# A change to a kernel

A Trainium2 kernel in Tile for eight cores. Each change is traced through the code before it is run; then its result is given, and at the end why.

## The reference

~~~python
import numpy as np
import jax
import jax.numpy as jnp
def _softmax(x, axis=-1):
    return jax.nn.softmax(x, axis=axis)
def _gelu(x):
    return jax.nn.gelu(x, approximate=True)
def _silu(x):
    return jax.nn.silu(x)
def _sigmoid(x):
    return jax.nn.sigmoid(x)
def _layernorm(x, axis=-1, eps=1e-05):
    m = jnp.mean(x, axis=axis, keepdims=True)
    v = jnp.var(x, axis=axis, keepdims=True)
    return (x - m) / jnp.sqrt(v + eps)
def _scatter_add(tgt, idx, src, axis=0):
    return tgt.at[idx].add(src)
def _segment_sum(src, seg, n):
    return jax.ops.segment_sum(src, seg, n)
kernel_name = 'mk_adaln_ffn_d1_seqx_r4_720240'
def setup_float32(seed: int=0):
    np.random.seed(seed)
    _w = jnp.asarray
    def _rec_inputs():
        import jax
        import jax.numpy as jnp
        _rk = jax.random.key(0)
        x = 7.22e-05 + 1 * jax.random.normal(jax.random.fold_in(_rk, 1), (8, 256, 512), jnp.float32)
        _lenS = 256 - jax.random.randint(jax.random.fold_in(_rk, 7), (8,), 0, max(1, 256 // 4) + 1, jnp.int32)
        _lenS2 = 256 - jax.random.randint(jax.random.fold_in(_rk, 8), (8,), 0, max(1, 256 // 4) + 1, jnp.int32)
        cond_2048 = jax.random.bernoulli(jax.random.fold_in(_rk, 11), 0.8975, (8, 512)).astype(jnp.float32)
        return (x, cond_2048)
    x, cond_2048 = _rec_inputs()
    def _L0_cond_setup():
        import jax, jax.numpy as jnp
        import numpy as np
        import math
        D_MODEL = 256
        NUM_HEAD = 16
        NEG_INF = -1e+30
        key = jax.random.key(0)
        k_x, k_m, k_q, k_k, k_v = jax.random.split(key, 5)
        B, C, T = (4, D_MODEL, 512)
        x = jax.random.normal(k_x, (B, C, T), dtype=jnp.float32)
        mask = (jax.random.uniform(k_m, (B, T)) < 0.9).astype(jnp.float32)
        limit = math.sqrt(6.0 / (C + C))
        Wq = jax.random.uniform(k_q, (C, C), minval=-limit, maxval=limit, dtype=jnp.float32)
        Wk = jax.random.uniform(k_k, (C, C), minval=-limit, maxval=limit, dtype=jnp.float32)
        Wv = jax.random.uniform(k_v, (C, C), minval=-limit, maxval=limit, dtype=jnp.float32)
        b = jnp.zeros((1,), dtype=jnp.float32)
        return {'x': x, 'mask': mask, 'Wq': Wq, 'Wk': Wk, 'Wv': Wv, 'b': b}
    _L0_cond_all = _L0_cond_setup()
    _L0_cond_in = {k: v for k, v in _L0_cond_all.items() if k in ('Wq', 'Wk', 'Wv', 'b')}
    del _L0_cond_all
    def _L0_ffn_setup():
        import jax, jax.numpy as jnp
        import numpy as np
        EPS = 1e-05
        def rms_norm(x):
            return x * jax.lax.rsqrt(jnp.mean(x * x, axis=-1, keepdims=True) + EPS)
        def act_quant(x):
            scale = 127.0 / jnp.clip(jnp.max(jnp.abs(x), axis=-1, keepdims=True), 1e-05)
            q = jnp.clip(jnp.round(x * scale), -128.0, 127.0) / scale
            return x + jax.lax.stop_gradient(q - x)
        def weight_quant(w):
            scale = 1.0 / jnp.clip(jnp.mean(jnp.abs(w)), 1e-05)
            q = jnp.clip(jnp.round(w * scale), -1.0, 1.0) / scale
            return w + jax.lax.stop_gradient(q - w)
        def bitlinear158(x, w, b):
            xq = act_quant(rms_norm(x))
            wq = weight_quant(w)
            return jnp.einsum('bsd,od->bso', xq, wq) + b
        def layer_norm(x, g, b):
            mu = jnp.mean(x, axis=-1, keepdims=True)
            var = jnp.mean((x - mu) ** 2, axis=-1, keepdims=True)
            return (x - mu) * jax.lax.rsqrt(var + EPS) * g + b
        key = jax.random.key(0)
        ks = jax.random.split(key, 3)
        d, inner = (512, 2048)
        x = jax.random.normal(ks[0], (4, 512, d), dtype=jnp.float32)
        w1 = jax.random.normal(ks[1], (inner, d), dtype=jnp.float32) * 0.02
        b1 = jnp.zeros((inner,), jnp.float32)
        ln_g = jnp.ones((inner,), jnp.float32)
        ln_b = jnp.zeros((inner,), jnp.float32)
        w2 = jax.random.normal(ks[2], (d, inner), dtype=jnp.float32) * 0.02
        b2 = jnp.zeros((d,), jnp.float32)
        return {'x': x, 'w1': w1, 'b1': b1, 'ln_g': ln_g, 'ln_b': ln_b, 'w2': w2, 'b2': b2}
    _L0_ffn_all = _L0_ffn_setup()
    _L0_ffn_in = {k: v for k, v in _L0_ffn_all.items() if k in ('w1', 'b1', 'ln_g', 'ln_b', 'w2', 'b2')}
    del _L0_ffn_all
    return {'x': x, 'cond_2048': cond_2048, 'L0_cond_Wq': _L0_cond_in['Wq'], 'L0_cond_Wk': _L0_cond_in['Wk'], 'L0_cond_Wv': _L0_cond_in['Wv'], 'L0_cond_b': _L0_cond_in['b'], 'L0_ffn_w1': _L0_ffn_in['w1'], 'L0_ffn_b1': _L0_ffn_in['b1'], 'L0_ffn_ln_g': _L0_ffn_in['ln_g'], 'L0_ffn_ln_b': _L0_ffn_in['ln_b'], 'L0_ffn_w2': _L0_ffn_in['w2'], 'L0_ffn_b2': _L0_ffn_in['b2']}
def reference_float32(x, cond_2048, L0_cond_Wq, L0_cond_Wk, L0_cond_Wv, L0_cond_b, L0_ffn_w1, L0_ffn_b1, L0_ffn_ln_g, L0_ffn_ln_b, L0_ffn_w2, L0_ffn_b2):
    import jax
    import jax.numpy as jnp
    def _L0_cond_ref(x, mask, Wq, Wk, Wv, b):
        import jax, jax.numpy as jnp
        import numpy as np
        import math
        D_MODEL = 256
        NUM_HEAD = 16
        NEG_INF = -1e+30
        B, C, T = x.shape
        H = NUM_HEAD
        Dh = C // H
        def proj(W):
            y = jnp.einsum('oc,bct->bto', W, x)
            return y.reshape(B, T, H, Dh).transpose(0, 2, 1, 3)
        Q, K, V = (proj(Wq), proj(Wk), proj(Wv))
        att = jnp.einsum('bhqd,bhkd->bhqk', Q, K) * (1.0 / math.sqrt(Dh))
        att = att + b[0]
        m = mask[:, None, None, :]
        att = att * m + (1.0 - m) * NEG_INF
        att = jax.nn.softmax(att, axis=-1)
        y = jnp.einsum('bhqk,bhkd->bhqd', att, V)
        y = y.transpose(0, 2, 1, 3).reshape(B, T, C)
        return y.transpose(0, 2, 1)
    def _L0_ffn_ref(x, w1, b1, ln_g, ln_b, w2, b2):
        import jax, jax.numpy as jnp
        import numpy as np
        EPS = 1e-05
        def rms_norm(x):
            return x * jax.lax.rsqrt(jnp.mean(x * x, axis=-1, keepdims=True) + EPS)
        def act_quant(x):
            scale = 127.0 / jnp.clip(jnp.max(jnp.abs(x), axis=-1, keepdims=True), 1e-05)
            q = jnp.clip(jnp.round(x * scale), -128.0, 127.0) / scale
            return x + jax.lax.stop_gradient(q - x)
        def weight_quant(w):
            scale = 1.0 / jnp.clip(jnp.mean(jnp.abs(w)), 1e-05)
            q = jnp.clip(jnp.round(w * scale), -1.0, 1.0) / scale
            return w + jax.lax.stop_gradient(q - w)
        def bitlinear158(x, w, b):
            xq = act_quant(rms_norm(x))
            wq = weight_quant(w)
            return jnp.einsum('bsd,od->bso', xq, wq) + b
        def layer_norm(x, g, b):
            mu = jnp.mean(x, axis=-1, keepdims=True)
            var = jnp.mean((x - mu) ** 2, axis=-1, keepdims=True)
            return (x - mu) * jax.lax.rsqrt(var + EPS) * g + b
        h = jax.nn.silu(bitlinear158(x, w1, b1))
        h = jax.nn.gelu(h, approximate=False)
        h = layer_norm(h, ln_g, ln_b)
        return bitlinear158(h, w2, b2)
    x = x + _L0_ffn_ref(_L0_cond_ref(x, cond_2048, L0_cond_Wq, L0_cond_Wk, L0_cond_Wv, L0_cond_b), L0_ffn_w1, L0_ffn_b1, L0_ffn_ln_g, L0_ffn_ln_b, L0_ffn_w2, L0_ffn_b2)
    return x
_drawn_inputs = setup_float32
def setup_float32(seed=0):
    import zlib
    import numpy as np
    out = dict(_drawn_inputs(seed))
    spreads = {'L0_ffn_b1': (0.0, 0.1),
     'L0_ffn_ln_g': (1.0, 0.2),
     'L0_ffn_ln_b': (0.0, 0.1),
     'L0_ffn_b2': (0.0, 0.1)}
    factors = {}
    for name, (base, spread) in spreads.items():
        noise = np.random.default_rng([zlib.crc32(name.encode()), seed]).standard_normal(out[name].shape)
        drawn = base * np.exp(spread * noise) if base else spread * noise
        out[name] = jnp.asarray(drawn.astype(out[name].dtype))
    for name, factor in factors.items():
        out[name] = (out[name] * factor).astype(out[name].dtype)
    return out
def setup_inputs():
    return {k: jnp.asarray(v).astype(jnp.bfloat16) for k, v in setup_float32(0).items()}
def reference(**inputs):
    out = reference_float32(**{k: v.astype(jnp.float32) for k, v in inputs.items()})
    return jax.tree.map(lambda v: v.astype(jnp.bfloat16), out)
~~~

## The kernel

This version passes the check below.

~~~python
import contextlib
from concourse import bass, mybir
from concourse.kernels.custom_comms.mesh import tile_mesh_allgather_device
AF = mybir.ActivationFunctionType
ALU = mybir.AluOpType
AX = mybir.AxisListType
BF = mybir.dt.bfloat16
F32 = mybir.dt.float32
F16 = mybir.dt.float16
I16 = mybir.dt.int16
ENG = mybir.EngineType
NCORE = 8
RG = [list(range(NCORE))]
C = 256
T = 512
INNER = 2048
EPS = 1e-5
QFLOOR = 1e-5 * (1e-5 ** 0.5)
F16_MAGIC = 1536.0
NG = 4
R, J = 64, 2
W, D = INNER // J, T // J
def input_shard_spec():
    s = ("core_a", "core_b", "hbm")
    return {
        "x": (s, None, None),
        "cond_2048": (s, None),
        "L0_ffn_w1": (s, None),
        "L0_ffn_w2": (None, s),
    }
def kernel(tc, ins, outs):
    nc = tc.nc
    V, S, G, PE = nc.vector, nc.scalar, nc.gpsimd, nc.tensor
    out = outs[0]
    x, mask = ins["x"], ins["cond_2048"]
    with contextlib.ExitStack() as st:
        cp = st.enter_context(tc.sbuf_pool(name="const", bufs=1))
        wp = st.enter_context(tc.sbuf_pool(name="work", bufs=2))
        ps_s = st.enter_context(tc.psum_pool(name="ps_s", bufs=2))
        ps_av = st.enter_context(tc.psum_pool(name="ps_av", bufs=1))
        ps_m = st.enter_context(tc.psum_pool(name="ps_m", bufs=3))
        st.enter_context(tc.manual_schedule(engines={ENG.PE, ENG.Activation, ENG.DVE, ENG.Pool}))
        GUARDED = {ENG.PE, ENG.Activation, ENG.DVE, ENG.Pool, ENG.SP}
        cache = {}
        def tile(name, shape, dt):
            if name not in cache:
                cache[name] = cp.tile(shape, dt, name=name)
            return cache[name]
        def misc(shape, dt, name):
            return ps_m.tile(shape, dt, name=name, tag="misc")
        wq = {n: tile("w_" + n, [128, 2, C], BF) for n in ("Wq", "Wk", "Wv")}
        xs = tile("xs", [128, 2, T], BF)
        w1s = tile("w1s", [128, 2, T], BF)
        w2s = tile("w2s", [128, 4, 256], BF)
        mrow = tile("mrow", [4, 128], BF)
        def load_w(e, n, ob):
            e.dma_start(out=wq[n][:, ob], in_=ins["L0_cond_" + n][ob * 128:(ob + 1) * 128, :])
        load_w(nc.sync, "Wq", 0)
        load_w(nc.scalar, "Wk", 0)
        for a in range(2):
            (nc.sync, nc.scalar)[a].dma_start(out=xs[:, a], in_=x[0, a * 128:(a + 1) * 128, :])
        nc.sync.dma_start(out=w1s[:], in_=ins["L0_ffn_w1"].rearrange("(a p) t -> p a t", p=128))
        nc.sync.dma_start(out=wq["Wv"][:], in_=ins["L0_cond_Wv"].rearrange("(a p) c -> p a c", p=128))
        nc.sync.dma_start(out=mrow[:], in_=mask.rearrange("o (a p) -> (o a) p", p=128))
        load_w(nc.scalar, "Wq", 1)
        load_w(nc.scalar, "Wk", 1)
        nc.sync.dma_start(out=w2s[:], in_=ins["L0_ffn_w2"].rearrange("(a p) t -> p a t", p=128))
        ident = tile("ident", [128, 128], BF)
        identf = tile("identf", [128, 128], F32)
        ident16 = tile("ident16", [128, 128], F16)
        ones = tile("ones", [128, 128], F32)
        warm = tile("warm", [128, T], BF)
        nhalf = tile("nhalf", [128, 1], F32)
        onesb = tile("onesb", [128, 1], BF)
        nmagic = tile("nmagic", [128, 1], F32)
        magic = tile("magic", [128, 1], F32)
        bsum = tile("bsum", [128, 128], F32)
        swap = tile("swap", [128, 128], F32)
        wTq = tile("wTq", [128, 2, C], BF)
        wTk = tile("wTk", [128, 2, C], BF)
        hmask = tile("hmask", [128, 8], F32)
        wTv = tile("wTv", [128, 2, C], BF)
        vaug = tile("vaug", [128, 4, 16, 32], BF)
        V.memset(warm[:], 0.0)
        G.memset(ones[:], 1.0)
        G.affine_select(identf[:], ones[:], pattern=[[-1, 128]], compare_op=ALU.is_equal,
                        fill=0.0, base=0, channel_multiplier=1)
        V.tensor_copy(ident[:], identf[:])
        V.tensor_reduce(hmask[:], identf[:].rearrange("p (h d) -> p h d", d=16), AX.X, ALU.add)
        G.memset(vaug[:].rearrange("p a b c -> p (a b c)"), 0.0)
        G.memset(nhalf[:], -0.5)
        G.memset(onesb[:], 1.0)
        G.memset(nmagic[:], -F16_MAGIC)
        G.memset(magic[:], F16_MAGIC)
        G.tensor_copy(ident16[:], identf[:])
        bv = bsum[:].rearrange("p (j r) -> p j r", j=J)
        G.tensor_tensor(bv, identf[:, 0:R].unsqueeze(1).to_broadcast([128, J, R]),
                        identf[:, R:2 * R].unsqueeze(1).to_broadcast([128, J, R]), ALU.add)
        G.tensor_tensor(swap[:], bsum[:], identf[:], ALU.subtract)
        wps = ps_s.tile([128, 2, T], F32, name="sc", tag="sc")
        def warm_up(n):
            for i in range(n):
                PE.matmul(wps[:, 0], warm[:, :128], warm[:], start=True, stop=True)
        def w_transposed(n, ob, dst, evac):
            p = misc([128, 2, 128], BF, "wT_ps")
            for cb in range(2):
                PE.transpose(p[:, cb], wq[n][:, ob, cb * 128:(cb + 1) * 128], ident[:])
            evac(dst[:, :, ob * 128:(ob + 1) * 128], p[:])
        QT = tile("QT", [128, 2, T], BF)
        KT = tile("KT", [128, 2, T], BF)
        KZ = tile("KZ", [128, 16, T], BF)
        def proj(hg, w, dst):
            p = misc([128, T], F32, "pj_ps")
            for kc in range(2):
                PE.matmul(p[:], w[:, kc, hg * 128:(hg + 1) * 128], xs[:, kc], start=kc == 0, stop=kc == 1)
            return lambda evac: evac(dst[:, hg], p[:])
        def k_heads(E, *hs):
            for h in hs:
                E.tensor_scalar(KZ[:, h], KT[:, h // 8], hmask[:, h % 8:h % 8 + 1], None, ALU.mult)
        mcol = tile("mcol", [128, 4], F32)
        def mask_column():
            p = misc([128, 4], BF, "mcol_ps")
            PE.transpose(p[:], mrow[:], ident[:4, :4])
            V.tensor_copy(mcol[:], p[:])
            V.tensor_copy(vaug[:, :, :, 16:17], mcol[:].unsqueeze(2).unsqueeze(3).to_broadcast([128, 4, 16, 1]))
        def vproj(tt):
            p = misc([128, C], F32, "v_ps")
            for kc in range(2):
                PE.matmul(p[:], xs[:, kc, tt * 128:(tt + 1) * 128], wTv[:, kc], start=kc == 0, stop=kc == 1)
            V.tensor_scalar(vaug[:, tt, :, 0:16], p[:].rearrange("p (h d) -> p h d", d=16),
                            mcol[:, tt:tt + 1], None, ALU.mult)
        W1T = tile("W1T", [128, 8, 4, 256], BF)
        W2T = tile("W2T", [128, 8, 2, T], BF)
        asum = [tile(f"asum{i}", [128, 1], F32) for i in range(2)]
        asums = [tile(f"asums{i}", [128, 8, 1], F32) for i in range(2)]
        wmean = [tile(f"wmean{i}", [128, 1], F32) for i in range(2)]
        wm127 = [tile(f"wm127{i}", [128, 1], F32) for i in range(2)]
        thr = [tile(f"thr{i}", [128, 1], F32) for i in range(2)]
        nthr = [tile(f"nthr{i}", [128, 1], F32) for i in range(2)]
        oall = [tile(f"oall{g}", [128, 8, D], BF) for g in range(NG)]
        shared = [a[:] for a in asums] + [W1T[:], W2T[:]] + [o[:] for o in oall]
        exchange = contextlib.ExitStack()
        ccs = []
        def open_exchange():
            ccs.append(exchange.enter_context(tc.collective(replica_groups=RG, shared_outs=shared, sems=len(shared))))
        def share(i, dst, src):
            ccs[0].remote_dma_broadcast_einops(dst, src, remote_sem=ccs[0].sems[i], repeat="R p f -> S p R f")
        def arrived(i):
            ccs[0].wait_inc(ccs[0].sems[i], 16, acquire=[shared[i]])
        def weight_sum(i, w, E):
            wf = w[:].rearrange("p a b -> p (a b)")
            if E is V:
                V.tensor_reduce(asum[i][:], wf, AX.X, ALU.add, apply_absolute_value=True)
            else:
                S.activation(tile("jw", [128, 1024], BF)[:], wf, AF.Abs, accum_out=asum[i][:])
            share(i, asums[i][:], asum[i][:])
        def weight_means(i):
            p = misc([128, 8], F32, "as_ps")
            PE.matmul(p[:], ones[:], asums[i][:, :, 0], start=True, stop=True)
            m = wmean[i]
            V.tensor_reduce(m[:], p[:], AX.X, ALU.add)
            V.tensor_scalar(m[:], m[:], 1.0 / (INNER * T), 1e-5, ALU.mult, ALU.max)
            V.tensor_scalar(thr[i][:], m[:], 0.5, None, ALU.mult)
            V.tensor_scalar(nthr[i][:], m[:], -0.5, None, ALU.mult)
            V.tensor_scalar(wm127[i][:], m[:], 1.0 / 127.0, None, ALU.mult)
        def ternary(i, w):
            pos = wp.tile([128, 1024], BF, name="pos")
            neg = wp.tile([128, 1024], BF, name="neg")
            tern = tile(f"tern{i}", [128, 1024], BF)
            wf = w[:].rearrange("p a b -> p (a b)")
            V.tensor_scalar(pos[:], wf, thr[i][:], None, ALU.is_gt)
            V.tensor_scalar(neg[:], wf, nthr[i][:], None, ALU.is_lt)
            V.tensor_tensor(tern[:], pos[:], neg[:], ALU.subtract)
        def ternary_T(i, nb):
            p = misc([128, 1024], BF, "tern_ps")
            tv = cache[f"tern{i}"][:].rearrange("p (a b) -> p a b", a=nb)
            nk = 1024 // nb // 128
            pv = p[:].rearrange("p (k b) -> p k b", k=nk)
            for a in range(nb):
                for k in range(nk):
                    PE.transpose(pv[:, k, a * 128:(a + 1) * 128], tv[:, a, k * 128:(k + 1) * 128], ident[:])
            V.tensor_copy(tile(f"mine{i}", [128, 1024], BF)[:], p[:])
        def weights_send(i):
            share(2 + i, (W1T, W2T)[i][:].rearrange("p r k c -> p r (k c)"), cache[f"mine{i}"][:])
        def late(out_ap, in_ap):
            nc.sync.dma_start(out=out_ap, in_=in_ap)
        b1 = tile("b1", [128, INNER], BF)
        lng = tile("lng", [128, W], BF)
        lnb = tile("lnb", [128, W], BF)
        xr = tile("xr", [128, NG, D], BF)
        br = tile("br", [128, D], BF)
        xb = tile("xb", [128, NG, D], F32)
        def late_loads():
            late(b1[:], ins["L0_ffn_b1"][:].unsqueeze(0).to_broadcast([128, INNER]))
            for t, n in ((lng, "L0_ffn_ln_g"), (lnb, "L0_ffn_ln_b")):
                for j in range(J):
                    late(t[j * R:(j + 1) * R, :], ins[n][j * W:(j + 1) * W].unsqueeze(0).to_broadcast([R, W]))
            for j in range(J):
                sl, dl = slice(j * R, (j + 1) * R), slice(j * D, (j + 1) * D)
                late(xr[sl], x[0].rearrange("(g r) t -> r g t", r=R)[:, :, dl])
                late(br[sl], ins["L0_ffn_b2"][dl].unsqueeze(0).to_broadcast([R, D]))
            late(mbc[:], mask[0:1, :].to_broadcast([128, T]))
            late(bcol[:], ins["L0_cond_b"][:].unsqueeze(0).to_broadcast([128, 1]))
        mbc = tile("mbc", [128, T], BF)
        bcol = tile("bcol", [128, 1], BF)
        def residual():
            G.tensor_tensor(xb[:], xr[:], br[:].unsqueeze(1).to_broadcast([128, NG, D]), ALU.add)
        steps = [(sg, kt, hp) for sg in range(4) for kt in range(4) for hp in range(2)]
        scs, avs, pts = {}, {}, {}
        def scores(n):
            if n >= len(steps):
                return
            sg, kt, hp = steps[n]
            scs[n] = ps_s.tile([128, 2, T], F32, name="sc", tag="sc")
            for hh in range(2):
                h = sg * 4 + hp + 2 * hh
                if n == 0:
                    PE.matmul(scs[n][:, hh], KT[h * 16:h * 16 + 16, 0, :128], QT[h * 16:h * 16 + 16, 0, :],
                              start=True, stop=True)
                else:
                    PE.matmul(scs[n][:, hh], KZ[:, h, kt * 128:(kt + 1) * 128], QT[:, h // 8, :],
                              start=True, stop=True)
        def exp(n):
            pts[n] = wp.tile([128, 2, T], BF, name="pt", bufs=4)
            S.activation(pts[n][:], scs.pop(n)[:], AF.Exp, scale=0.25)
        def values(n):
            sg, kt, hp = steps[n]
            if (kt, hp) == (0, 0):
                avs[sg] = ps_av.tile([128, 4, 4, 32], F32, name="av", tag="av")
            pt = pts.pop(n)
            for hh in range(2):
                h = hp + 2 * hh
                for qt in range(4):
                    PE.matmul(avs[sg][:, qt, h, :], pt[:, hh, qt * 128:(qt + 1) * 128], vaug[:, kt, sg * 4 + h, :],
                              start=(kt == 0 and h == 0 and qt == 0), stop=kt == 3, skip_group_check=True)
        def col(g, name):
            return tile(f"{name}{g}", [128, 1], F32)[:]
        recs = tile("recs", [128, NG, 4, 4, 1], F32)
        def normalize(g):
            p = avs[g]
            yT = tile(f"yT{g}", [128, 4, R], BF)
            rec = recs[:, g]
            V.reciprocal(rec, p[:, :, :, 16:17])
            V.tensor_tensor(yT[:].rearrange("p q (h d) -> p q h d", d=16), p[:, :, :, 0:16],
                            rec.to_broadcast([128, 4, 4, 16]), ALU.mult)
        def quant(qs, amax):
            V.tensor_scalar(qs, amax, QFLOOR, 1.0 / 127.0, ALU.max, ALU.mult)
            V.reciprocal(qs, qs)
        ycs = {}
        def rows(g):
            yc = misc([128, T], BF, "yc_ps")
            for qt in range(4):
                for j in range(J):
                    PE.transpose(yc[j * R:(j + 1) * R, qt * 128:(qt + 1) * 128], cache[f"yT{g}"][:, qt], ident[:])
            V.tensor_reduce(col(g, "am"), yc[:], AX.X, ALU.max, apply_absolute_value=True)
            quant(col(g, "qs"), col(g, "am"))
            ycs[g] = yc
        def squares(g):
            yT = cache[f"yT{g}"]
            G.tensor_tensor(tile(f"ysq{g}", [128, 4, R], BF)[:], yT[:], yT[:], ALU.mult)
        qbs = {}
        def row_sums(g):
            p = qbs[g] = misc([128, R + 1], F32, "qb_ps")
            for qt in range(4):
                for j in range(J):
                    PE.matmul(p[j * R:(j + 1) * R, R:], cache[f"ysq{g}"][:, qt], onesb[:], start=qt == 0, stop=qt == 3)
        def quantize(g):
            row_sums(g)
            qb = qbs[g]
            PE.matmul(qb[:, :R], col(g, "qs")[:R].to_broadcast([R, 128]), identf[:R, :R], start=True, stop=True)
            yi = wp.tile([128, 4, R], I16, name="yi")
            V.tensor_tensor(yi[:], cache[f"yT{g}"][:], qb[:, :R].unsqueeze(1).to_broadcast([128, 4, R]), ALU.mult)
            V.tensor_scalar(col(g, "dq"), qb[:, R:], 1.0 / T, EPS, ALU.mult, ALU.add)
            G.tensor_tensor(col(g, "dq"), col(g, "dq"), nhalf[:], ALU.pow)
            V.tensor_copy(tile(f"xq{g}", [128, 4, R], BF)[:], yi[:])
        def dequant(dq, amax, k, E=V):
            E.tensor_scalar(dq, dq, amax, 1e-5, ALU.mult, ALU.max)
            E.tensor_scalar(dq, dq, wm127[k][:], None, ALU.mult)
        def scale1(g):
            dequant(col(g, "dq"), col(g, "am"), 0)
            V.reciprocal(col(g, "rdq"), col(g, "dq"))
            V.tensor_scalar(tile(f"dg{g}", [128, R], BF)[:], ident[:, :R], col(g, "rdq"), None, ALU.mult)
            V.tensor_scalar(col(g, "hd"), col(g, "dq"), 0.5, None, ALU.mult)
        f1ps = {}
        def ffn1(g, c, ks, wide=False):
            if (g, c) not in f1ps:
                if wide:
                    f1ps[g, c] = ps_s.tile([128, 512], F32, name="f1_ps", tag="sc")[:]
                else:
                    f1ps[g, c] = misc([128, 512], F32, "f1_ps")[:]
            p = f1ps[g, c]
            for k in ks:
                for j in range(J):
                    c0 = j * W + c * 512
                    if k < 4:
                        lhsT, rhs = cache[f"xq{g}"][:, k], W1T[:, c0 // 256:c0 // 256 + 2, k, :]
                    else:
                        lhsT, rhs = cache[f"dg{g}"][:], b1[:, c0:c0 + 512]
                    PE.matmul(p[j * R:(j + 1) * R], lhsT, rhs, start=k == 0, stop=k == 4)
        ths = {}
        def tanh(g, c):
            p = f1ps[g, c]
            th = wp.tile([128, 512], BF, name="th", bufs=3)
            S.activation(th[:], p, AF.Tanh, scale=col(g, "hd"))
            ths[g, c] = th
        def umul(g, c):
            V.scalar_tensor_tensor(tile(f"u{g}{c}", [128, 512], BF)[:], ths[g, c][:], 1.0, f1ps[g, c],
                                   ALU.add, ALU.mult)
        def gelu_table():
            S.activation(tile("gt", [128, 1], F32)[:], nhalf[:], AF.Gelu)
        def sums(g, c):
            return tile(f"sm{g}{c}", [128, 2], F32)[:]
        def gpart(g, c):
            return tile(f"g{g}{c}", [128, 512], BF)[:]
        def gelu(g, *cs):
            for c in cs or (0, 1):
                S.activation(gpart(g, c), cache[f"u{g}{c}"][:], AF.Gelu, scale=col(g, "hd"),
                             accum_out=sums(g, c)[:, 0:1])
        def gelu_sq(g, *cs):
            for c in cs or (0, 1):
                S.activation(tile(f"jb{g}", [128, W], BF)[:, :512], gpart(g, c), AF.Square,
                             accum_out=sums(g, c)[:, 1:2])
        def row_stats(g):
            for c in range(2):
                V.scalar_tensor_tensor(tile(f"jb{g}", [128, W], BF)[:, :512], gpart(g, c), 1.0, gpart(g, c),
                                       ALU.mult, ALU.mult, accum_out=sums(g, c)[:, 1:2])
        def ln_stats(g):
            p = misc([128, 2], F32, "xs_ps")
            for c in range(2):
                PE.matmul(p[:], bsum[:], sums(g, c), start=c == 0, stop=c == 1)
            nmu, e2, var = col(g, "nmu"), col(g, "e2"), col(g, "var")
            V.tensor_scalar(nmu, p[:, 0:1], -1.0 / INNER, None, ALU.mult)
            V.tensor_scalar(e2, p[:, 1:2], 1.0 / INNER, EPS, ALU.mult, ALU.add)
            V.scalar_tensor_tensor(var, nmu, nmu, e2, ALU.mult, ALU.subtract, reverse1=True)
            G.tensor_tensor(var, var, nhalf[:], ALU.pow)
        def ln_norm(g):
            hn = tile(f"hn{g}", [128, W], BF)
            for c in range(2):
                V.tensor_scalar(hn[:, c * 512:(c + 1) * 512], gpart(g, c), col(g, "nmu"), col(g, "var"),
                                ALU.add, ALU.mult)
        def ln_gain(g, E):
            E.tensor_tensor(cache[f"hn{g}"][:], cache[f"hn{g}"][:], lng[:], ALU.mult)
        def ln_bias(g, E):
            E.tensor_tensor(cache[f"hn{g}"][:], cache[f"hn{g}"][:], lnb[:], ALU.add)
        def absmax(g):
            V.tensor_reduce(col(g, "a2"), cache[f"hn{g}"][:], AX.X, ALU.max, apply_absolute_value=True)
        def amax(g):
            p = misc([128, 1], F32, "am_ps")
            PE.matmul(p[:], swap[:], col(g, "a2"), start=True, stop=True)
            V.tensor_scalar(col(g, "am2"), p[:], col(g, "a2"), None, ALU.max)
            quant(col(g, "q2"), col(g, "am2"))
        def hn_sq(g):
            S.activation(tile(f"jb{g}", [128, W], BF)[:], cache[f"hn{g}"][:], AF.Square, accum_out=col(g, "s2"))
        def scale2_pool(g):
            p = misc([128, 1], F32, "xs_ps")
            PE.matmul(p[:], bsum[:], col(g, "s2"), start=True, stop=True)
            V.tensor_scalar(col(g, "d2"), p[:], 1.0 / INNER, EPS, ALU.mult, ALU.add)
            G.tensor_tensor(col(g, "d2"), col(g, "d2"), nhalf[:], ALU.pow)
        def scale2(g):
            dequant(col(g, "d2"), col(g, "am2"), 1, G)
        NB = W // 128
        HB = NB // 2
        def hq(g, E=None):
            for c in range(2):
                dst, src = tile(f"hq{g}{c}", [128, 512], F16)[:], cache[f"hn{g}"][:, c * 512:(c + 1) * 512]
                if E is S:
                    S.activation(dst, src, AF.Identity, scale=col(g, "q2"), bias=magic[:])
                else:
                    V.tensor_scalar(dst, src, col(g, "q2"), F16_MAGIC, ALU.mult, ALU.add)
        def busy(n, p=None):
            if p is None:
                p = misc([128, 512], F32, "busy_ps")[:]
            for i in range(n):
                PE.matmul(p, ident[:], xs[:, 0], start=True, stop=True)
        def hT(g, c, E, wide=False):
            if wide:
                p = ps_s.tile([128, HB, 128], F16, name="hT_ps", tag="sc")
            else:
                p = misc([128, HB, 128], F16, "hT_ps")
            for b in range(HB):
                PE.transpose(p[:, b], cache[f"hq{g}{c}"][:, b * 128:(b + 1) * 128], ident16[:])
            t = tile(f"hT{g}{c}", [128, HB, 128], BF)
            if E is V:
                V.tensor_scalar(t[:], p[:], -F16_MAGIC, None, ALU.add)
            else:
                S.activation(t[:], p[:], AF.Identity, bias=nmagic[:])
        f2ps = {}
        def ffn2(g, pool="sc", cs=(0, 1)):
            if g not in f2ps:
                if pool == "sc":
                    f2ps[g] = ps_s.tile([128, T], F32, name="f2_ps", tag="sc")
                else:
                    f2ps[g] = ps_av.tile([128, T], F32, name="f2_ps", tag="av")
            p = f2ps[g][:, :D]
            for c in cs:
                for b in range(HB):
                    for j in range(J):
                        it = j * NB + c * HB + b
                        for jj in range(J):
                            PE.matmul(p[jj * R:(jj + 1) * R], cache[f"hT{g}{c}"][:, b, j * R:(j + 1) * R],
                                      W2T[:, it // 2, it % 2, jj * D:(jj + 1) * D],
                                      start=(c, b, j) == (0, 0, 0), stop=(c, b, j) == (1, HB - 1, J - 1))
        def output(g):
            V.scalar_tensor_tensor(tile(f"o{g}", [128, D], BF)[:], f2ps[g][:, :D], col(g, "d2"), xb[:, g],
                                   ALU.mult, ALU.add)
        def output_slow(g):
            t = tile(f"ot{g}", [128, D], F32)
            S.activation(t[:], f2ps[g][:, :D], AF.Copy, scale=col(g, "d2"))
            G.tensor_tensor(tile(f"o{g}", [128, D], BF)[:], t[:], xb[:, g], ALU.add)
        def send(g):
            share(4 + g, oall[g][:], cache[f"o{g}"][:])
        def store(g):
            arrived(4 + g)
            for j in range(J):
                (nc.sync, nc.scalar if g == 3 else nc.sync)[j].dma_start(
                    out=out[:, g * R:(g + 1) * R, j * D:(j + 1) * D].rearrange("b r d -> r b d"),
                    in_=oall[g][j * R:(j + 1) * R])
        flag = tile("flag", [1, 1], mybir.dt.int32)
        inside = tile("inside", [128, NG * 16], F32)
        below = tile("below", [128, NG * 16], F32)
        def guard_check():
            r = recs[:].rearrange("p g a b o -> p (g a b o)")
            G.tensor_scalar(inside[:], r, 1e-30, None, ALU.is_ge)
            G.tensor_scalar(below[:], r, 1e30, None, ALU.is_le)
            G.tensor_tensor(inside[:], inside[:], below[:], ALU.mult)
        def guard_flag():
            p = misc([1, NG * 16], F32, "in_ps")
            PE.matmul(p[:], ones[:, 0:1], inside[:], start=True, stop=True)
            cnt = tile("cnt", [1, 1], F32)
            V.tensor_reduce(cnt[:], p[:], AX.X, ALU.add)
            V.tensor_scalar(flag[:], cnt[:], float(128 * NG * 16), None, ALU.is_lt)
        def safe_attention():
            vun = tile("vun", [128, 4, C], BF)
            nb = tile("nb", [128, T], F32)
            bf = tile("bf", [128, 1], F32)
            V.tensor_copy(bf[:], bcol[:])
            V.tensor_scalar(nb[:], mbc[:], 1e30, -1e30, ALU.mult, ALU.add)
            for tt in range(4):
                p = misc([128, C], F32, "v_ps")
                for kc in range(2):
                    PE.matmul(p[:], xs[:, kc, tt * 128:(tt + 1) * 128], wTv[:, kc], start=kc == 0, stop=kc == 1)
                V.tensor_copy(vun[:, tt], p[:])
            for h in range(16):
                yT = cache[f"yT{h // 4}"]
                for qt in range(4):
                    p = misc([128, T], F32, "ss_ps")
                    PE.matmul(p[:], QT[:, h // 8, qt * 128:(qt + 1) * 128], KZ[:, h, :], start=True, stop=True)
                    s = wp.tile([128, T], F32, name="ss")
                    nm = wp.tile([128, 1], F32, name="nm")
                    sm = wp.tile([128, 1], F32, name="ssum")
                    e = wp.tile([128, T], BF, name="se")
                    eT = wp.tile([128, 4, 128], BF, name="seT")
                    V.tensor_scalar(s[:], p[:], 0.25, bf[:], ALU.mult, ALU.add)
                    V.tensor_tensor(s[:], s[:], mbc[:], ALU.mult)
                    V.tensor_tensor(s[:], s[:], nb[:], ALU.add)
                    V.tensor_reduce(nm[:], s[:], AX.X, ALU.max)
                    V.tensor_scalar(nm[:], nm[:], -1.0, None, ALU.mult)
                    S.activation(e[:], s[:], AF.Exp, bias=nm[:], accum_out=sm[:])
                    pT = misc([128, 4, 128], BF, "sT_ps")
                    for kt in range(4):
                        PE.transpose(pT[:, kt], e[:, kt * 128:(kt + 1) * 128], ident[:])
                    V.tensor_copy(eT[:], pT[:])
                    pv = misc([128, 16], F32, "sv_ps")
                    for kt in range(4):
                        PE.matmul(pv[:], eT[:, kt], vun[:, kt, h * 16:(h + 1) * 16], start=kt == 0, stop=kt == 3)
                    V.reciprocal(sm[:], sm[:])
                    V.tensor_scalar(yT[:, qt, h % 4 * 16:h % 4 * 16 + 16], pv[:], sm[:], None, ALU.mult)
        rvs = []
        def guard_load():
            rvs.append(nc.values_load(flag[:], engines=GUARDED, min_val=0, max_val=1))
        def guarded(rest):
            with tc.If(rvs[0] < 1, preferred_fallthrough_block=True) as usual:
                rest()
            with usual.Else():
                safe_attention()
                f1ps.clear()
                for f, a in list(pieces):
                    f(*a)
                rest()
        open_exchange()
        warm_up(4)
        w_transposed("Wq", 0, wTq, V.tensor_copy)
        w_transposed("Wk", 0, wTk, S.copy)
        warm_up(2)
        eq = proj(0, wTq, QT)
        ek = proj(0, wTk, KT)
        eq(S.copy)
        ek(V.tensor_copy)
        weight_sum(0, w1s, S)
        scores(0)
        k_heads(V, 1, 3)
        for ob in range(2):
            w_transposed("Wv", ob, wTv, V.tensor_copy)
        k_heads(V, 0, 2)
        k_heads(G, 4, 6)
        arrived(0)
        k_heads(G, 5, 7)
        scores(1)
        mask_column()
        vproj(0)
        def project(hg, w, dst):
            proj(hg, w, dst)(V.tensor_copy)
        pieces = []
        def run(f, *a):
            pieces.append((f, a))
            f(*a)
        L = lambda f, *a: (lambda: f(*a))
        P = lambda f, *a: (lambda: run(f, *a))
        def F(g, c, *ks):
            return P(ffn1, g, c, ks)
        plan = {
            0: [L(vproj, 1)],
            1: [L(w_transposed, "Wq", 1, wTq, V.tensor_copy)],
            2: [L(weight_means, 0), L(ternary, 0, w1s)],
            3: [L(w_transposed, "Wk", 1, wTk, V.tensor_copy), L(vproj, 2)],
            4: [L(project, 1, wTq, QT)],
            5: [L(ternary_T, 0, 2), L(weights_send, 0)],
            6: [L(vproj, 3)],
            8: [P(squares, 0)],
            9: [L(project, 1, wTk, KT)],
            10: [P(rows, 0), L(k_heads, G, 12, 14)],
            11: [L(k_heads, V, 8, 10)],
            12: [P(quantize, 0), L(k_heads, V, 9, 11), L(arrived, 2)],
            13: [P(scale1, 0), L(weight_sum, 1, w2s, V)],
            14: [F(0, 0, 0, 1), residual],
            15: [F(0, 0, 2)],
            16: [],
            17: [P(squares, 1), F(0, 0, 3, 4), L(arrived, 1)],
            18: [P(rows, 1), L(weight_means, 1)],
            19: [P(tanh, 0, 0), P(umul, 0, 0), F(0, 1, 0, 1), L(ternary, 1, w2s)],
            20: [P(quantize, 1), F(0, 1, 2)],
            21: [P(scale1, 1), F(0, 1, 3, 4), L(k_heads, V, 13, 15)],
            22: [L(ternary_T, 1, 4), L(weights_send, 1)],
            23: [P(tanh, 0, 1), P(umul, 0, 1)],
            25: [P(squares, 2), F(1, 0, 0, 1)],
            26: [P(rows, 2)],
            27: [P(gelu, 0), F(1, 0, 2, 3, 4), P(quantize, 2), F(1, 1, 0, 1, 2, 3, 4),
                 P(tanh, 1, 0), P(umul, 1, 0), F(2, 0, 0, 1, 2, 3), P(scale1, 2), P(tanh, 1, 1), P(umul, 1, 1),
                 F(2, 0, 4), P(gelu, 1), F(2, 1, 0, 1, 2, 3, 4), P(row_stats, 0), P(ln_stats, 0), P(busy, 3),
                 P(gelu_sq, 1, 0), P(tanh, 2, 0), P(gelu_sq, 1, 1), P(tanh, 2, 1), P(umul, 2, 0),
                 P(ln_norm, 0), P(ln_gain, 0, V), P(ln_stats, 1), P(busy, 3), P(ln_bias, 0, V), P(umul, 2, 1)],
            28: [P(ln_norm, 1), P(ln_gain, 1, V), L(arrived, 3), P(busy, 1)],
            29: [P(ln_bias, 1, G), P(absmax, 0), P(busy, 1)],
        }
        late_loads()
        for n in range(32):
            exp(n)
            scores(n + 2)
            if n:
                values(n - 1)
            if n % 8 == 0 and n:
                normalize(n // 8 - 1)
            for piece in plan.get(n, ()):
                piece()
        values(31)
        def busy1(n):
            if (3, 0) not in f1ps:
                f1ps[3, 0] = ps_s.tile([128, 512], F32, name="f1_ps", tag="sc")[:]
            busy(n, f1ps[3, 0])
        def busy2(n):
            if 0 not in f2ps:
                f2ps[0] = ps_av.tile([128, T], F32, name="f2_ps", tag="av")
            busy(n, f2ps[0][:])
        def busy3(n):
            f2ps[1] = ps_s.tile([128, T], F32, name="f2_ps", tag="sc")
            busy(n, f2ps[1][:])
        normalize(3)
        run(gelu_table)
        run(squares, 3)
        guard_check()
        run(busy1, 3)
        run(amax, 0)
        run(rows, 3)
        run(hq, 0)
        run(busy1, 3)
        run(gelu, 2)
        run(gelu_sq, 2, 0)
        run(quantize, 3)
        run(hT, 0, 0, V)
        run(hT, 0, 1, V)
        guard_flag()
        run(scale1, 3)
        run(hn_sq, 0)
        run(ffn1, 3, 0, (0, 1, 2, 3, 4), True)
        guard_load()
        run(absmax, 1)
        run(ffn1, 3, 1, (0, 1, 2, 3, 4), True)
        run(tanh, 3, 0)
        run(umul, 3, 0)
        run(gelu_sq, 2, 1)
        run(tanh, 3, 1)
        run(gelu, 3, 0)
        run(gelu_sq, 3, 0)
        run(umul, 3, 1)
        run(amax, 1)
        run(ln_stats, 2)
        run(gelu, 3, 1)
        run(gelu_sq, 3, 1)
        run(ln_norm, 2)
        run(hq, 1, S)
        run(ffn2, 0, "av")
        run(scale2_pool, 0)
        run(scale2, 0)
        run(ln_stats, 3)
        run(ln_gain, 2, V)
        run(ln_bias, 2, V)
        run(hT, 1, 0, S)
        run(hT, 1, 1, S)
        def rest():
            f2ps.pop(1, None)
            f2ps.pop(2, None)
            f2ps.pop(3, None)
            busy3(4)
            output_slow(0)
            send(0)
            run(hn_sq, 1)
            absmax(2)
            amax(2)
            hq(2, S)
            ln_norm(3)
            ln_gain(3, V)
            ln_bias(3, V)
            ffn2(1)
            hT(2, 0, S)
            hT(2, 1, S)
            scale2_pool(1)
            scale2(1)
            absmax(3)
            amax(3)
            output_slow(1)
            send(1)
            hn_sq(2)
            hq(3)
            ffn2(2, "sc", (0,))
            hn_sq(3)
            hT(3, 0, V)
            hT(3, 1, S)
            ffn2(2, "sc", (1,))
            scale2_pool(2)
            scale2(2)
            scale2_pool(3)
            scale2(3)
            store(0)
            output(2)
            send(2)
            ffn2(3)
            store(1)
            output(3)
            send(3)
            store(2)
            store(3)
        guarded(rest)
        exchange.close()
~~~

## The check

Each version is built for the chip and then run in the instruction-level simulator with its race detector on. The run must end, and the outputs must be finite and agree with the reference within bounds. A version can fail by a data race, a semaphore race, a deadlock, NaN or inf, wrong values, a read of memory that it has not written, or a refusal by the build. The simulator fills memory that was never written with NaN and refuses most reads of bytes that still belong to an earlier tile. Tile gives a tile its slot at its first write; tiles of one tag take their slots in the order in which the code first writes them, while other ready work may be reordered; a deadlock over slots is found when the kernel is built.

## Change 1, to the kernel above

~~~diff
--- before.py
+++ after.py
@@ -16,6 +16,7 @@
 INNER = 2048
 EPS = 1e-5
 QFLOOR = 1e-5 * (1e-5 ** 0.5)
+SHIFT, BOUND = -50.0, 110.0
 F16_MAGIC = 1536.0
 NG = 4
 R, J = 64, 2
@@ -71,6 +72,7 @@
         ones = tile("ones", [128, 128], F32)
         warm = tile("warm", [128, T], BF)
         nhalf = tile("nhalf", [128, 1], F32)
+        shift = tile("shift", [128, 1], F32)
         onesb = tile("onesb", [128, 1], BF)
         nmagic = tile("nmagic", [128, 1], F32)
         magic = tile("magic", [128, 1], F32)
@@ -89,6 +91,7 @@
         V.tensor_reduce(hmask[:], identf[:].rearrange("p (h d) -> p h d", d=16), AX.X, ALU.add)
         G.memset(vaug[:].rearrange("p a b c -> p (a b c)"), 0.0)
         G.memset(nhalf[:], -0.5)
+        G.memset(shift[:], SHIFT)
         G.memset(onesb[:], 1.0)
         G.memset(nmagic[:], -F16_MAGIC)
         G.memset(magic[:], F16_MAGIC)
@@ -207,6 +210,17 @@
             G.tensor_tensor(xb[:], xr[:], br[:].unsqueeze(1).to_broadcast([128, NG, D]), ALU.add)
         steps = [(sg, kt, hp) for sg in range(4) for kt in range(4) for hp in range(2)]
         scs, avs, pts = {}, {}, {}
+        escale = [tile(f"escale{hg}", [128, 1], F32) for hg in range(2)]
+        def bound(hg):
+            mq, mk = tile(f"mq{hg}", [128, 1], F32), tile(f"mk{hg}", [128, 1], F32)
+            V.tensor_reduce(mq[:], QT[:, hg], AX.X, ALU.max, apply_absolute_value=True)
+            V.tensor_reduce(mk[:], KT[:, hg], AX.X, ALU.max, apply_absolute_value=True)
+            V.tensor_tensor(mq[:], mq[:], mk[:], ALU.mult)
+        def bound_scale(hg):
+            p = misc([128, 8], F32, "bd_ps")
+            PE.matmul(p[:], cache[f"mq{hg}"][:].to_broadcast([128, 128]), hmask[:], start=True, stop=True)
+            V.tensor_reduce(cache[f"mk{hg}"][:], p[:], AX.X, ALU.max)
+            V.tensor_scalar(escale[hg][:], cache[f"mk{hg}"][:], 4.0 * BOUND, 0.25, ALU.is_le, ALU.mult)
         def scores(n):
             if n >= len(steps):
                 return
@@ -222,7 +236,7 @@
                               start=True, stop=True)
         def exp(n):
             pts[n] = wp.tile([128, 2, T], BF, name="pt", bufs=4)
-            S.activation(pts[n][:], scs.pop(n)[:], AF.Exp, scale=0.25)
+            S.activation(pts[n][:], scs.pop(n)[:], AF.Exp, scale=escale[steps[n][0] // 2][:], bias=shift[:])
         def values(n):
             sg, kt, hp = steps[n]
             if (kt, hp) == (0, 0):
@@ -240,7 +254,8 @@
             p = avs[g]
             yT = tile(f"yT{g}", [128, 4, R], BF)
             rec = recs[:, g]
-            V.reciprocal(rec, p[:, :, :, 16:17])
+            V.tensor_scalar(rec, p[:, :, :, 16:17], 1e-38, None, ALU.max)
+            V.reciprocal(rec, rec)
             V.tensor_tensor(yT[:].rearrange("p q (h d) -> p q h d", d=16), p[:, :, :, 0:16],
                             rec.to_broadcast([128, 4, 4, 16]), ALU.mult)
         def quant(qs, amax):
@@ -428,7 +443,8 @@
             PE.matmul(p[:], ones[:, 0:1], inside[:], start=True, stop=True)
             cnt = tile("cnt", [1, 1], F32)
             V.tensor_reduce(cnt[:], p[:], AX.X, ALU.add)
-            V.tensor_scalar(flag[:], cnt[:], float(128 * NG * 16), None, ALU.is_lt)
+            V.tensor_scalar(cnt[:], cnt[:], escale[0][0:1], escale[1][0:1], ALU.mult, ALU.mult)
+            V.tensor_scalar(flag[:], cnt[:], float(128 * NG), None, ALU.is_lt)
         def safe_attention():
             vun = tile("vun", [128, 4, C], BF)
             nb = tile("nb", [128, T], F32)
@@ -485,10 +501,12 @@
         eq = proj(0, wTq, QT)
         ek = proj(0, wTk, KT)
         eq(S.copy)
-        ek(V.tensor_copy)
+        ek(S.copy)
         weight_sum(0, w1s, S)
+        bound(0)
         scores(0)
         k_heads(V, 1, 3)
+        bound_scale(0)
         for ob in range(2):
             w_transposed("Wv", ob, wTv, V.tensor_copy)
         k_heads(V, 0, 2)
@@ -522,8 +540,8 @@
             11: [L(k_heads, V, 8, 10)],
             12: [P(quantize, 0), L(k_heads, V, 9, 11), L(arrived, 2)],
             13: [P(scale1, 0), L(weight_sum, 1, w2s, V)],
-            14: [F(0, 0, 0, 1), residual],
-            15: [F(0, 0, 2)],
+            14: [F(0, 0, 0, 1), residual, L(bound, 1)],
+            15: [L(bound_scale, 1), F(0, 0, 2)],
             16: [],
             17: [P(squares, 1), F(0, 0, 3, 4), L(arrived, 1)],
             18: [P(rows, 1), L(weight_means, 1)],
~~~

### Trace

1. The diff by hunk.
 - Constants: `SHIFT, BOUND = -50.0, 110.0`.
 - New SBUF tile `shift` [128,1] F32, filled by `G.memset(shift[:], SHIFT)`.
 - New `escale0/1`, and `mq`/`mk` made per `hg`; new functions `bound` (V only) and `bound_scale` (one misc PSUM tile `bd_ps`, a PE matmul, two V instructions).
 - `exp`: scale becomes `escale[steps[n][0] // 2]`, bias becomes `shift`.
 - `normalize`: a clamp at 1e-38 into `rec`, then an in-place reciprocal.
 - `guard_flag`: the count is multiplied by both scales; the threshold becomes `128 * NG`.
 - Prologue: `ek(S.copy)`, `bound(0)` before `scores(0)`, `bound_scale(0)` after `k_heads(V, 1, 3)`.
 - Plan: `bound(1)` at 14, `bound_scale(1)` at 15.

2. The `shift` tile. Pool writes it in the setup and ScalarE first reads it at `exp(0)`, much later in program order. Shape [128,1] F32 in SBUF is a legal pointer bias; `hq` with `E is S` also passes a pointer scale and bias. The Trainium skill, page ScalarE: Activation LUTs, gives `func(scale * in + bias)` with [128,1] pointer operands. Tile supplies the Pool-to-ScalarE wait from the recorded write and read.

3. `bound(0)`. It reads `QT[:, 0]` and `KT[:, 0]`, each [128,512] BF. Their writers are `eq(S.copy)` and `ek(S.copy)`, both traced before it. Nothing else writes group 0: `project(1, ...)` writes `dst[:, 1]`. Output is F32 [128,1]; the operation is a maximum, so no low-precision sum arises. The following `tensor_tensor` takes two SBUF inputs, `mq` and `mk`, both starting at partition 0, so both are in the same quadrant. It writes in place over `mq` with identical indices.

4. `bound_scale(0)`. The matmul has lhsT `mq` broadcast to [128,128] and rhs `hmask` [128,8], both F32 in SBUF, output [128,8] F32 in PSUM: 32 bytes of one bank. Out[m,h] = sum over p of mq[p]*hmask[p,h]. `hmask` is the reduction of identity rows over 16-wide blocks, so hmask[p,h] = 1 exactly for p//16 = h. Each of the 8 columns is therefore a head's bound, repeated on all 128 partitions. A broadcast stationary operand of this kind already stands in `quantize`, with 64 rows; 128 rows at start partition 0 fit the array. The `start=True, stop=True` group is complete in itself.
 The name lookup `cache[f"mq{hg}"]` finds what `bound` made, since `bound(0)` runs first. `mk0` is overwritten after `mq` consumed it, on the same engine, with the dependency tracked. No other tile bears the names `mq0`, `mk0` or `escale0`; `col(0,"am")` yields `am0`.

5. Does the prologue form a cycle through the engines? ScalarE: wTk evacuation, `eq`, `ek`, `weight_sum`. V: wTq evacuation, `bound(0)` (needs `eq` and `ek`), `k_heads(V,1,3)`, the reduce of `bd_ps`, the Wv evacuations. PE: projections, `scores(0)`, the bd matmul (needs V's `bound(0)`), then Wv transposes. Every wait points backwards in program order. ScalarE's `ek` needs only PE's projection. No cycle.
 Misc slots, three of them: wTq→0, wTk→1, pj(Q)→2, pj(K)→0, bd→1, Wv0→2, Wv1→0, `mcol_ps`→1. bd reuses wTk's slot, already evacuated by ScalarE. Wv1 waits for `ek`, now on ScalarE, before anything ScalarE needs from Wv1. `mcol_ps` waits for V's bd reduce, which precedes V's mask copy. Closed.

6. Plan steps 14 and 15. `QT[:,1]` is written at step 4 and `KT[:,1]` at step 9 through `project`, so `bound(1)` at 14 reads written bytes. At 14 `F(0,0,0,1)` opens a misc tile that lives until `umul` at 19. At 15 bd is the next misc tile; `quantize`'s `qb_ps` of step 12 is finished with once V computes `yi` and `dq`, both before step 15 on V. Two live tiles at most with three slots. At 18 `rows(1)` and `weight_means(1)` then take slots whose readers are earlier V instructions: bd's reader is at 15. A further slot is free while f1 holds one.
 The matmul for bd sits between k=0,1 and k=2 of the f1 group. Does its `start=True` clear f1's accumulation bits? The Trainium skill, page PSUM, says the clear covers only the bank holding that output, and two live PSUM tiles are padded to separate banks. f1's bits survive.

7. First read of `escale1`. `steps[n]` has sg = n // 8; for n=0, 0//2=0; for n=15, sg=1 → 0; for n=16, sg=2 → 1; for n=31, sg=3 → 1. `exp(16)` is traced after `plan[15]`, so the write precedes it. Head h//8 of QT is group sg//2, so the right scale meets the right group.
 New dependency: `exp(16)` waits for V at step 15, which waits for PE's bd matmul, behind `ffn1(0,0)` that needs `arrived(2)`. Could another core hold that back on `exp(16)`? Remote W1T comes from `weights_send(0)` at step 5, built from `ternary_T(0)`, whose inputs are `weight_means(0)` and `arrived(0)`, all before step 16. Each core can send before any core reaches `exp(16)`. No cross-core cycle; only some stall.

8. Values of the bound on this data. Wq entries are uniform within sqrt(6/512)=0.108, variance about 0.0039; times 256 inputs of unit variance gives Q and K of standard deviation about 1. The maximum over 512 tokens is about 3 to 4, the product about 9 to 16, and 16 of them sum to roughly 150 to 230. The limit is 4*110=440, so `is_le` gives 1 and `escale` is 0.25.

9. Range after the shift. Scaled scores are about ±6, so exponents are about −56 to −44: 5e-25 to 8e-20, normal in BF and F32. The denominator is about 460 * 1.65 * 1.9e-22 = 1.5e-19. The shift cancels in the quotient, and BF rounding is relative, so accuracy is kept.
 `rec` = about 7e18, between 1e-30 and 1e30, so `guard_check` still counts every one. The 1e-38 clamp does not act here; were it reached, 1/1e-38 = 1e38 is finite and would be flagged by the 1e30 test.
 Shapes: `recs[:, g]` is [128,4,4,1] and `p[:, :, :, 16:17]` is [128,4,4,1]. One PSUM input with immediates is legal on V. The in-place reciprocal follows on the same engine with a tracked wait, as Tile removes that burden.

10. `guard_flag`. `cnt` is at most 128*4*16 = 8192; times 0.25*0.25 it is 512 exactly. The threshold `128 * NG` is 512, and 512 < 512 is false, so flag = 0 and the usual branch is taken. Had either scale been 0, the count would be 0 and the flag 1. The operands `escale[0][0:1]` and `escale[1][0:1]` are [1,1] F32, the same dtype, matching `cnt` [1,1], all at partition 0. Both were written before the loop ended.

11. The Else branch. `pieces` holds only `run` calls; `bound` and `bound_scale` go in through `L`, so they are not replayed, and `safe_attention` does not use `escale`. `safe_attention` writes `yT` itself, so the changed `normalize` is not needed there. The semaphores of `share` and `arrived` are untouched by the diff. New SBUF is a few 4-byte columns.

12. Weighing. No fault was found. The riskiest new access is `exp(16)` reading `escale1`, which hangs on a matmul queued behind the weight exchange; `15: [L(bound_scale, 1), F(0, 0, 2)]` writes it one step ahead, and the sends at step 5 do not depend on it. The next is the interleaved bd matmul beside an open f1 group, closed by separate banks. The forecast is that the version passes.

Verdict before the run: it passes the check (chance of passing: 91 in 100).

### Result

The version passed the check.

## Why change 1 passed

A near version produced NaN or inf:

~~~text
concourse.bass_interp.WorkerFailure: Worker process crashed during simulation: 1 (exit code 1), 2 (exit code 1), 3 (exit code 1), 4 (exit code 1), 5 (exit code 1), 6 (exit code 1), 7 (exit code 1), 8 (exit code 1)
Worker 1 raised bass_rust.NonfiniteError: dt.float32@sc_220_set:[[1024, 128], [1, 1024]]_acted has 45583 nonfinite elements, 34.777069091796875%
(The other workers' errors are in this exception's `raised`, and on stderr.)
~~~

From that version to this one (the hunks that bear on the fault; 4 others are left out):

~~~diff
--- before.py
+++ after.py
@@ -17,4 +17,5 @@
 EPS = 1e-5
 QFLOOR = 1e-5 * (1e-5 ** 0.5)
+SHIFT, BOUND = -50.0, 110.0
 F16_MAGIC = 1536.0
 NG = 4
@@ -90,4 +92,5 @@
         G.memset(vaug[:].rearrange("p a b c -> p (a b c)"), 0.0)
         G.memset(nhalf[:], -0.5)
+        G.memset(shift[:], SHIFT)
         G.memset(onesb[:], 1.0)
         G.memset(nmagic[:], -F16_MAGIC)
@@ -208,4 +211,15 @@
         steps = [(sg, kt, hp) for sg in range(4) for kt in range(4) for hp in range(2)]
         scs, avs, pts = {}, {}, {}
+        escale = [tile(f"escale{hg}", [128, 1], F32) for hg in range(2)]
+        def bound(hg):
+            mq, mk = tile(f"mq{hg}", [128, 1], F32), tile(f"mk{hg}", [128, 1], F32)
+            V.tensor_reduce(mq[:], QT[:, hg], AX.X, ALU.max, apply_absolute_value=True)
+            V.tensor_reduce(mk[:], KT[:, hg], AX.X, ALU.max, apply_absolute_value=True)
+            V.tensor_tensor(mq[:], mq[:], mk[:], ALU.mult)
+        def bound_scale(hg):
+            p = misc([128, 8], F32, "bd_ps")
+            PE.matmul(p[:], cache[f"mq{hg}"][:].to_broadcast([128, 128]), hmask[:], start=True, stop=True)
+            V.tensor_reduce(cache[f"mk{hg}"][:], p[:], AX.X, ALU.max)
+            V.tensor_scalar(escale[hg][:], cache[f"mk{hg}"][:], 4.0 * BOUND, 0.25, ALU.is_le, ALU.mult)
         def scores(n):
             if n >= len(steps):
@@ -223,5 +237,5 @@
         def exp(n):
             pts[n] = wp.tile([128, 2, T], BF, name="pt", bufs=4)
-            S.activation(pts[n][:], scs.pop(n)[:], AF.Exp, scale=60.0)
+            S.activation(pts[n][:], scs.pop(n)[:], AF.Exp, scale=escale[steps[n][0] // 2][:], bias=shift[:])
         def values(n):
             sg, kt, hp = steps[n]
@@ -429,5 +444,6 @@
             cnt = tile("cnt", [1, 1], F32)
             V.tensor_reduce(cnt[:], p[:], AX.X, ALU.add)
-            V.tensor_scalar(flag[:], cnt[:], float(128 * NG * 16), None, ALU.is_lt)
+            V.tensor_scalar(cnt[:], cnt[:], escale[0][0:1], escale[1][0:1], ALU.mult, ALU.mult)
+            V.tensor_scalar(flag[:], cnt[:], float(128 * NG), None, ALU.is_lt)
         def safe_attention():
             vun = tile("vun", [128, 4, C], BF)
~~~

It could most easily have broken in `exp`, if an exponent passed float32's limit of about 88.7. That limit is float32 arithmetic, not a skill-page rule. `bound_scale` sums, per head, max|Q|·max|K| over 16 dimensions, a ceiling on any raw score. `4.0 * BOUND, 0.25, ALU.is_le, ALU.mult` gives scale 0.25 only if that ceiling is at most 440. The exponent then stays at or below 0.25·440 − 50 = 60. Otherwise the scale is 0, the exponent is −50, and the zeroed count selects `safe_attention` (that arm not run).

The near version has `scale=60.0` with no shift and no scale check. Raw scores have a standard deviation of about 4, so any score above 88.7/60 ≈ 1.48 overflows, an estimated 36% or so. The message reports 45583 nonfinite elements, and 45583/131072 is 34.78%, for an activated `sc` tile. The 60.0 is enough to cause this: on these inputs the 0.25 of the kernel above, which has no shift either, stayed finite.

The message does not name the instruction, but it reports an activated tile named `sc` of 128 by 1024 elements. `scs[n]` is [128, 2, 512], and `exp` is the only activation in the code that reads a tile of that name.

On a chip. No chip run of this version is shown, and a pass in the simulator leaves that open.

The trace in hindsight. The forecast was right. Steps 8 and 9 decided it: escale 0.25 and exponents near −56 to −44. Step 9 relied on typical scores ("about ±6"); the certain ceiling, 110 − 50 = 60, was not written down. Step 8's 9 to 16 times 16 is 144 to 256, still under 440. Step 6 rested on a guess, "A further slot is free while f1 holds one", about which misc slot is reused; the pass settles that the build finds no slot cycle. The pass also shows that the stall of step 7 did not become a deadlock in this run.

To carry over. When the scale or bias of an exponential changes, compute the largest exponent from a guaranteed bound on its input against float32's limit near 88.7, and follow the case where the bound fails to its fallback.
